# A change to a kernel

A Trainium2 kernel in raw Bass. Each change is traced through the code before it is run; then its result is given, and at the end why.

## The inputs

From the reference program:

~~~python
kernel_name = 'mk_flamingo_gated_d4_seqx_r8_16d327'
~~~

The reference program's inputs, by name, type and shape:

~~~text
x: float32 [4, 512, 128]
ctx_1024: float32 [4, 77, 128]
mask_SxS2_bk0: bool [512, 77]
mask_BxS2_ik0: int32 [4, 77]
mask_BxS2_if1: int32 [4, 77]
g_xattn: float32 [4]
g_ffn: float32 [4]
L0_xattn_Wq: float32 [128, 128]
L0_xattn_bq: float32 [128]
L0_xattn_Wk: float32 [128, 128]
L0_xattn_bk: float32 [128]
L0_xattn_Wv: float32 [128, 128]
L0_xattn_bv: float32 [128]
L0_xattn_Wo: float32 [128, 128]
L0_xattn_bo: float32 [128]
L0_ffn_Win: float32 [128, 64]
L0_ffn_bin_: float32 [64]
L0_ffn_W1: float32 [64, 16]
L0_ffn_b1: float32 [64, 16]
L0_ffn_W2: float32 [64, 16]
L0_ffn_b2: float32 [64]
L0_ffn_Wout: float32 [64, 128]
L0_ffn_bout: float32 [128]
L1_xattn_Wq: float32 [128, 128]
L1_xattn_bq: float32 [128]
L1_xattn_Wk: float32 [128, 128]
L1_xattn_bk: float32 [128]
L1_xattn_Wv: float32 [128, 128]
L1_xattn_bv: float32 [128]
L1_xattn_Wo: float32 [128, 128]
L1_xattn_bo: float32 [128]
L1_xattn_w1: float32 [64, 3]
L1_xattn_b1: float32 [64]
L1_xattn_w2: float32 [64, 64]
L1_xattn_b2: float32 [64]
L1_xattn_w3: float32 [1, 64]
L1_xattn_b3: float32 [1]
L1_ffn_router_w: float32 [128, 4]
L1_ffn_router_b: float32 [4]
L1_ffn_w1: float32 [4, 128, 512]
L1_ffn_w3: float32 [4, 128, 512]
L1_ffn_w2: float32 [4, 512, 128]
L2_xattn_Wq: float32 [128, 128]
L2_xattn_bq: float32 [128]
L2_xattn_Wk: float32 [128, 128]
L2_xattn_bk: float32 [128]
L2_xattn_Wv: float32 [128, 128]
L2_xattn_bv: float32 [128]
L2_xattn_Wo: float32 [128, 128]
L2_xattn_bo: float32 [128]
L2_ffn_gate_w: float32 [8, 128]
L2_ffn_rms_w: float32 [128]
L2_ffn_W1: float32 [8, 352, 128]
L2_ffn_W2: float32 [8, 352, 128]
L2_ffn_W3: float32 [8, 128, 352]
L3_xattn_W: float32 [128, 128]
L3_xattn_diagonal: float32 [128]
L3_ffn_W_experts: float32 [8, 128, 128]
L3_ffn_b_experts: float32 [8, 128]
L3_ffn_W_router: float32 [8, 128]
L3_ffn_b_router: float32 [8]
~~~

## The kernel

This version passes the check below. Parts that the changes do not touch are left out, as marked.

~~~python
import math
from contextlib import ExitStack
from itertools import chain
import concourse.bass as bass
from concourse import mybir
F32 = mybir.dt.float32
F32R = mybir.dt.float32r
BF16 = mybir.dt.bfloat16
ALU = mybir.AluOpType
ACT = mybir.ActivationFunctionType
AX = mybir.AxisListType
P = 128
T = 4
N = P * T
B = 4
STREAMS = 4
SIDES = 2
S2 = 77
S2E = S2 + S2 % 2
H = 16
HD = 8
G = 4
J = H // G
ROOT = float(HD) ** -0.5
OFF = float(2.0 ** 100)
PAD = -3.0e38
LOG_T_MIN, LOG_T_MAX = math.log(0.1), math.log(10.0)
LN_EPS = 1e-5
RMS_EPS = 1e-6
LAYERS = 4
ATTENTIONS = 3 * STREAMS
LAG = 2
# ... lines 33 to 35 left out
F2 = 352
MOE3 = 8
EMAX = 8
QK = 96
LG = 16
M0, I0 = 64, 16
C0 = M0 * I0 // P
def kind(u):
    half, i = u
    if half == "A" and i >= ATTENTIONS:
        return "F3" if (i - ATTENTIONS) % 2 else "A3"
    return half + str(i // STREAMS)
def stream(u):
    half, i = u
    return (i - ATTENTIONS) // 2 if half == "A" and i >= ATTENTIONS else i % STREAMS
def side(u):
    return SIDES if u[0] == "A" else u[1] % SIDES
def source(u):
    half, i = u
    if half == "F":
        return ("A", i)
    if i >= ATTENTIONS:
        return ("A", i - 1) if kind(u) == "F3" else ("F", ATTENTIONS - STREAMS + stream(u))
    return ("F", i - STREAMS) if i >= STREAMS else None
def merged(a, f):
    out, done = [], {"A": 0.0, "F": 0.0}
    todo = {"A": [w / sum(a) for w in a], "F": [w / sum(f) for w in f]}
    while todo["A"] or todo["F"]:
        half = "A" if not todo["F"] or (todo["A"] and done["A"] <= done["F"]) else "F"
        done[half] += todo[half].pop(0)
        out.append(half)
    return out
def pieces(width):
    return [(o, min(P, width - o)) for o in range(0, width, P)]
class Signal:
    def __init__(self, sem, seen, counts, name):
        self.sem, self.counts = sem, counts.setdefault(name, {})
        self.seen, self.total = seen.get(name, {}), 0
    def up(self, *key, by=1):
        self.total += by
        self.counts[key] = self.total
        return (self.sem, by)
    def at(self, *key):
        return (self.sem, self.seen[key] if self.seen else 1)
def build(nc, a, out, seen, counts):
    with ExitStack() as ctx:
        sems = []
        def sb(name, shape, dt=F32):
            return ctx.enter_context(nc.sbuf_tensor(name, shape, dt))
        def sig(name):
            s = ctx.enter_context(nc.semaphore(name))
            sems.append(s)
            return Signal(s, seen, counts, name)
        bank = [ctx.enter_context(nc.psum_tensor(f"bank{i}", [P, 512], F32)) for i in range(8)]
# ... lines 90 to 101 left out
        Wv = [sb(f"Wv{l}", [P, P]) for l in range(3)]
# ... lines 103 to 123 left out
        m2_rms = sb("m2_rms", [P, 1])
# ... lines 125 to 133 left out
        KT = sb("KT", [QK + H, H, S2], F32R)
        VP = sb("VP", [S2, H, 32])
        lg = [sb(f"lg{s}", [P, T, LG]) for s in range(SIDES + 1)]
        x = [sb(f"x{b}", [P, T, P]) for b in range(STREAMS)]
        mk = [sb(f"mk{b}", [S2, 4]) for b in range(STREAMS)]
# ... lines 139 to 144 left out
        with ExitStack() as pro:
            def tmp(name, shape, dt=F32):
                return pro.enter_context(nc.sbuf_tensor(name, shape, dt))
# ... lines 148 to 165 left out
            NCH = MOE2 * F2 // P
# ... lines 167 to 190 left out
            def grouped(load, items):
                row, width = [], 0
                for src, dst in items:
                    k = src.shape[0]
                    if row and (width + k > 512):
                        groups.append((load, row))
                        row, width = [], 0
                    row.append((src, dst, width))
                    width += k
                groups.append((load, row))
            def split_parts(load, nat, w, count=NCH):
                grouped(load, [(nat[:, c, :], [part[:, c * P:(c + 1) * P] for part in w]) for c in range(count)])
                return list(range(len(groups) - -(-count // 4), len(groups)))
# ... lines 204 to 218 left out
            def kept(i):
                return (keptA if i % 2 and i not in split else keptD).at(i)
# ... lines 221 to 270 left out
            def _(act):
# ... lines 272 to 283 left out
                for i, (_, row) in enumerate(groups):
                    if i == first_turn:
                        act.wait_ge(*landed["m1"].at("all"))
                        for raw, w in ((raw_w1, m1_w1), (raw_w3, m1_w3)):
                            act.activation(w[0][:], raw, ACT.Copy).then_inc(*keptA.up("m1", w[0].name))
                    if i == m2_last:
                        act.wait_ge(*m1_low.at("m1_w3"))
# ... lines 291 to 307 left out
            def _(pool):
# ... lines 309 to 320 left out
                pool.affine_select(out=quad_b[:], in_=quad[:], compare_op=ALU.is_ge, fill=0.0, base=0,
                                   pattern=[[-32, 4], [-HD, J]], channel_multiplier=1).then_inc(*const.up("quad_low"))
                pool.wait_ge(*const.at("quad_low"))
                pool.affine_select(out=quad[:], in_=quad_b[:], compare_op=ALU.is_ge, fill=0.0, base=HD - 1,
                                   pattern=[[32, 4], [HD, J]], channel_multiplier=-1).then_inc(*const.up("quad"))
                for b in range(STREAMS):
                    pool.memset(ctxn[b][:, P:P + 1], 1.0)
# ... lines 328 to 451 left out
def main(nc, a, out, v):
    ctx, sb, sig, bank = v["ctx"], v["sb"], v["sig"], v["bank"]
    ident, identb = v["ident"], v["identb"]
    quad, hmask, ones, onesb, minus_half, gates_col = (v[n] for n in (
        "quad", "hmask", "ones", "onesb", "minus_half", "gates_col"))
    WqR, WkR, Wv, Wo, bo, ones_r, bcol, W3x, diag = (v[n] for n in (
        "WqR", "WkR", "Wv", "Wo", "bo", "ones_r", "bcol", "W3x", "diag"))
    t_w1b, t_b1, t_b2, t_w2T, t_w3, t_b3 = (v[n] for n in ("t_w1b", "t_b1", "t_b2", "t_w2T", "t_w3", "t_b3"))
    f0_in, f0_out, f0_cols, f0_bias = (v[n] for n in ("f0_in", "f0_out", "f0_cols", "f0_bias"))
    mask_q, mask_k = v["mask_q"], v["mask_k"]
    router = {"F1": (v["m1_router"], v["m1_rb"], MOE1), "F2": (v["m2_router"], None, MOE2),
              "F3": (v["m3_router"], v["m3_rb"], MOE3)}
    KT, VP, lg, pk = (v[n] for n in ("KT", "VP", "lg", "pk"))
    m1_w1, m1_w3, m1_w2, m2_w1, m2_w2, m2_w3, m2_rms, m3_w, m3_b = (v[n] for n in (
        "m1_w1", "m1_w3", "m1_w2", "m2_w1", "m2_w2", "m2_w3", "m2_rms", "m3_w", "m3_b"))
    def two(name, shape, dt=F32):
        return [sb(f"{name}{s}", shape, dt) for s in range(SIDES)]
    def three(name, shape, dt=F32):
        return [sb(f"{name}{s}", shape, dt) for s in range(SIDES + 1)]
    def each(name, shape, dt=F32):
        return [sb(f"{name}{b}", shape, dt) for b in range(STREAMS)]
    x, ctxn, mk, mr, x2p = (v[n] for n in ("x", "ctxn", "mk", "mr", "x2p"))
    in_x, in_ctx, masks_ready = (v[n] for n in ("in_x", "in_ctx", "masks_ready"))
    ctxT = each("ctxT", [P, S2])
    xfa = sb("xfa", [P, N])
    xff = two("xff", [P, N]) + [xfa]
    xna, xnf = sb("xna", [P, T, P]), sb("xnf", [P, T, P])
    stats = {"A": [sb("stats_a", [P, T, 6])] * (SIDES + 1), "F": two("stats_f", [P, T, 6])}
    mv = {"A": [sb("mv_a", [P, T, 2])] * (SIDES + 1), "F": two("mv_f", [P, T, 2])}
    rstd = {"A": [sb("rstd_a", [P, 4, T])] * (SIDES + 1), "F": two("rstd_f", [P, 4, T])}
# ... lines 482 to 486 left out
    xf_lo = [q[:, 1, :] for q in parts] + [Qs[:, 2, :]]
    gT = xfa[0:MOE3, :]
    nm = sb("nm", [P, T, H])
    ksum = sb("ksum", [P, G])
# ... lines 491 to 499 left out
    NPT = 5
    PTs = sb("PTs", [P, NPT, N])
    PT = [PTs[:, i, :] for i in range(NPT)]
# ... lines 503 to 512 left out
    Z = sb("Z", [P, 2, T, H])
# ... lines 514 to 518 left out
    (ctx_turned, ctx_ready, row_stats, mean_var, rstd_ready, x_normal,
     x_turned, xf_ready, xf_high, xf_low, x_done) = (sig(n) for n in (
        "ctx_turned ctx_ready row_stats mean_var rstd_ready x_normal "
        "x_turned xf_ready xf_high xf_low x_done").split())
    (k_psum, k_high, k_low, keys_ready, v_psum,
     values_ready, q_psum, q_high, q_low) = (sig(n) for n in (
        "k_psum k_high k_low keys_ready v_psum "
        "values_ready q_psum q_high q_low").split())
    (block_psum, maxima, maxima_turned, maxima_ready, block_less_max,
     block_exp, block_squared, temp_vector, temp_psum, temp_scalar) = (sig(n) for n in (
        "block_psum maxima maxima_turned maxima_ready block_less_max "
        "block_exp block_squared temp_vector temp_psum temp_scalar").split())
    (scores_psum, probs_ready, out_psum, out_kept, out_turned, out_divided,
     att_turned, attT_ready, x1_parts, x2_relu, x3_inverse) = (sig(n) for n in (
        "scores_psum probs_ready out_psum out_kept out_turned out_divided "
        "att_turned attT_ready x1_parts x2_relu x3_inverse").split())
    (logits_psum, logits_vector, logits_less_max, gates_exp, gates_turned,
     gates_ready) = (sig(n) for n in (
        "logits_psum logits_vector logits_less_max gates_exp gates_turned "
        "gates_ready").split())
    (chunk_psum, chunk_act, chunk_silu, chunk_ready, ffn_psum,
     oT_ready, result_psum, stored) = (sig(n) for n in (
        "chunk_psum chunk_act chunk_silu chunk_ready ffn_psum "
        "oT_ready result_psum stored").split())
    ov = out.rearrange("s (p t) d -> s p t d", t=T)
    MHA = ("A0", "A1", "A2")
    NS = T * G
    chunks = {"F1": [(e, i, o, m) for e in range(MOE1) for i, (o, m) in enumerate(pieces(F1))],
              "F2": [(e, i, o, m) for e in range(MOE2) for i, (o, m) in enumerate(pieces(F2))]}
    Q0 = 5
    S0 = Q0 + G
    S1 = S0 + NS
    RING = (1, 0, 2, 3)
    TURN = (4, 5)
    LATE = 2
    def ends_expert(k, n):
        return n + 1 == len(chunks[k]) or chunks[k][n + 1][0] > chunks[k][n][0]
    E3 = 4
    tiles = [(t, e) for t in range(T) for e in range(0, MOE3, E3)]
    def last_use(w):
        return result_psum.at(w) if kind(w) == "F0" else ffn_psum.at(w, "end")
    def by_dve(n):
        return n % 2 == 1
    def steps_pre(k):
        if k in MHA:
            return S1 + (13 if k == "A1" else 3)
        return {"F0": 5, "A3": 12}.get(k, 11)
    def steps_body(k):
        if k in MHA:
            return H + 1
        return {"A3": 3, "F0": 2 * (C0 + 1), "F3": len(tiles)}.get(k) or 3 * (len(chunks[k]) + LATE)
    def steps_tail(k):
        return 7 if k in MHA else 2 if k == "F0" else 0
    def weights_a(u):
        k = kind(u)
        if k in MHA:
            block, after = (1.8, 0.8) if k == "A1" else (0.5, 0.6)
            return [1.0] * S0 + [block] * NS + [after] * (steps_pre(k) - S1) + [0.75] * steps_body(k) + [0.6] * steps_tail(k)
        return [1.0] * (steps_pre(k) + steps_body(k))
    def steps_f(u):
        return steps_body(kind(u)) + steps_tail(kind(u))
    def weights_f(u):
        k = kind(u)
        if k == "F0":
            return [0.9, 0.9] * (C0 + 1) + [1.0] * steps_tail(k)
        return [0.7, 0.7, 1.1] * len(chunks[k]) + [0.1, 0.1, 1.1] * LATE
    beside = [[i + LAG] for i in range(ATTENTIONS - LAG)] + [[12, 13, 14, 15], [16, 17]]
    def turns():
        yield from "A" * len(weights_a(("A", 0)))
        yield from merged(weights_a(("A", 1)), [1.0] * steps_pre("F0"))
        for i in range(ATTENTIONS):
            yield from merged([w for j in beside[i] for w in weights_a(("A", j))], weights_f(("F", i)))
        for j in (18, 19):
            yield from "A" * len(weights_a(("A", j)))
    ORDER = list(turns())
    def ups():
        place, last, held = {(("F", 0), "x"): 6}, 4, None
        for i in range(ATTENTIONS):
            u, w = ("F", i), ("F", i + 1)
            n, m, sent = steps_f(u), 0 if i + 1 == ATTENTIONS else steps_pre(kind(w)), 0
            for at in range(n):
                if kind(u) in chunks and at % 3 == 0 and at // 3 < len(chunks[kind(u)]):
                    last = 10 - (held or last)
                    place[u, at // 3] = last
                while sent < m and (sent + 1) * n <= (at + 1) * m:
                    if sent in (3, 5):
                        held = 10 - last if kind(u) in chunks else 6
                        place[w, "x" if sent == 3 else "logits"] = held
                    if sent in (4, 6):
                        held = None
                    sent += 1
        return place
    UP = ups()
    def run(pre, body, tail):
        def attention():
            for i in range(ATTENTIONS + 2 * STREAMS):
                u = ("A", i)
                yield from chain(pre(u), body(u), tail(u))
        def feed_forward():
            yield from pre(("F", 0))
            for i in range(ATTENTIONS):
                u, n = ("F", i), steps_f(("F", i))
                last = i + 1 == ATTENTIONS
                m, ahead = (0, iter(())) if last else (steps_pre(kind(("F", i + 1))), pre(("F", i + 1)))
                sent = 0
                for at, _ in enumerate(chain(body(u), tail(u))):
                    while sent < m and (sent + 1) * n <= (at + 1) * m:
                        next(ahead)
                        sent += 1
                    yield
                assert sent == m and at + 1 == n and next(ahead, None) is None
        tracks = {"A": attention(), "F": feed_forward()}
        for half in ORDER:
            next(tracks[half])
        assert all(next(t, None) is None for t in tracks.values())
    with nc.Block() as block:
        @block.sync
        def _(sp):
            for b in range(STREAMS):
                sp.wait_ge(*x_done.at(("A", ATTENTIONS + 2 * b + 1)))
                sp.dma_start(ov[b], x[b][:]).then_inc(*stored.up(b, by=16))
            sp.wait_ge(*stored.at(STREAMS - 1))
        @block.gpsimd
        def _(pool):
            def pre(u):
                half, s, k, b = u[0], side(u), kind(u), stream(u)
                pool.wait_ge(*mean_var.at(u))
                pool.tensor_scalar_add(rstd[half][s][:, 0, :], mv[half][s][:, :, 1], LN_EPS).then_inc(*rstd_ready.up(u, "eps"))
                pool.wait_ge(*rstd_ready.at(u, "eps"))
                pool.tensor_tensor(rstd[half][s][:, 1, :], rstd[half][s][:, 0, :], minus_half[:], ALU.pow).then_inc(*rstd_ready.up(u))
                if k == "F2":
                    pool.wait_ge(*rstd_ready.at(u))
                    pool.tensor_tensor(rstd[half][s][:, 2, :], rstd[half][s][:, 1, :], rstd[half][s][:, 1, :], ALU.mult).then_inc(*rstd_ready.up(u, "sq"))
                    pool.wait_ge(*rstd_ready.at(u, "sq"))
                    pool.tensor_tensor(rstd[half][s][:, 2, :], rstd[half][s][:, 2, :], mv[half][s][:, :, 1], ALU.mult).then_inc(*rstd_ready.up(u, "ms"))
                    pool.wait_ge(*rstd_ready.at(u, "ms"))
                    pool.tensor_scalar_add(rstd[half][s][:, 2, :], rstd[half][s][:, 2, :], RMS_EPS).then_inc(*rstd_ready.up(u, "ms_eps"))
                    pool.wait_ge(*rstd_ready.at(u, "ms_eps"))
                    pool.tensor_tensor(rstd[half][s][:, 3, :], rstd[half][s][:, 2, :], minus_half[:], ALU.pow).then_inc(*rstd_ready.up(u, "rms"))
                for i in range(steps_pre(k)):
                    if k == "A1" and S0 + 3 <= i < S1 + 3:
                        n = i - S0 - 3
                        pool.wait_ge(*block_exp.at(u, n))
                        if n >= 4:
                            pool.wait_ge(*temp_vector.at(u, "sums", n - 4))
                        pool.tensor_tensor(Eq[:, n % 4, :], Eb[:, n % 4, :], Eb[:, n % 4, :], ALU.mult).then_inc(*block_squared.up(u, n))
                    yield
            def body(u):
                for _ in range(steps_body(kind(u))):
                    yield
            def tail(u):
                for _ in range(steps_tail(kind(u))):
                    yield
            run(pre, body, tail)
        @block.scalar
        def _(act):
            def copy_out(u, g):
                act.wait_ge(*out_psum.at(u, g))
                if g >= 2:
                    act.wait_ge(*out_turned.at(u, g - 2))
                elif g == 0 and u[1]:
                    act.wait_ge(*result_psum.at(("A", u[1] - 1)))
                act.activation(Os[:, g % 2, :], bank[2 + g % 2][:], ACT.Copy).then_inc(*out_kept.up(u, g))
            def pre(u):
                half, s, k, b = u[0], side(u), kind(u), stream(u)
                l = int(k[1])
                def normalized():
                    act.wait_ge(*x_turned.at(u, T - 1))
                    act.activation((xfa if half == "A" else xff[s])[:], bank[2 if half == "A" else UP[u, "x"]][:], ACT.Copy, scale=m2_rms[:, 0:1] if k == "F2" else 1.0) \
                        .then_inc(*xf_ready.up(u))
                for i in range(steps_pre(k)):
                    if k in MHA:
                        if i == 1 and k == "A0":
                            act.wait_ge(*ctx_turned.at(b))
                            act.activation(ctxT[b][:], bank[1][:, 0:S2], ACT.Copy).then_inc(*ctx_ready.up(b))
                        if i == 3:
                            if u[1]:
                                act.wait_ge(*keys_ready.at(("A", u[1] - 1), J - 1))
                            act.wait_ge(*k_psum.at(u))
                            for g in range(G):
                                act.activation(Ksp[:, g, :].bitcast(F32R), bank[0][0:QK, g * S2:(g + 1) * S2], ACT.Identity,
                                               bias=bcol[0:QK, l, 1, g:g + 1],
                                               accum_out=ksum[0:QK, g:g + 1] if l == 1 else None).then_inc(*k_high.up(u, g))
                            act.wait_ge(*v_psum.at(u))
                            act.activation(VP[:, :, 0:HD],
                                           bank[1][0:S2, 0:P].rearrange("p (h d) -> p h d", d=HD), ACT.Copy,
                                           scale=mk[b][:, 1:2] if l == 2 else 1.0).then_inc(*values_ready.up(u))
                        if i == 4:
                            normalized()
                        if Q0 < i <= Q0 + G:
                            g = i - Q0 - 1
                            act.wait_ge(*q_psum.at(u, g))
                            act.activation(Qs[0:QK, g, :], bank[RING[g % 4]][0:QK, :], ACT.Identity, bias=bcol[0:QK, l, 0, g:g + 1],
                                           accum_out=qsum[0:QK, g:g + 1] if l == 1 else None).then_inc(*q_high.up(u, g))
                        if l == 1 and S0 + 2 <= i < S1 + 2:
                            n = i - S0 - 2
                            t, g = n // G, n % G
                            act.wait_ge(*block_less_max.at(u, n))
                            if n >= 4:
                                act.wait_ge(*temp_vector.at(u, "sums", n - 4))
                            if by_dve(n):
                                op = act.activation(Eb[:, n % 4, :], Eb[:, n % 4, :], ACT.Exp, scale=ROOT)
                            for j in range(0 if by_dve(n) else J):
                                op = act.activation(Eb[:, n % 4, j * S2:(j + 1) * S2],
                                                    bank[RING[(G + n) % 4]][:, j * S2:(j + 1) * S2], ACT.Exp, scale=ROOT,
                                                    bias=nms[:, t, g * J + j:g * J + j + 1],
                                                    accum_out=Z[:, 0, t, g * J + j:g * J + j + 1])
                            op.then_inc(*block_exp.up(u, n))
                        if i == S1 + 2:
                            act.wait_ge(*maxima_turned.at(u))
                            for g in range(G):
                                act.activation(Qs[QK:QK + H, g, :], bank[3][QK:QK + H, :], ACT.Copy).then_inc(*maxima_ready.up(u, g))
                        if i == S1 + 6:
                            act.wait_ge(*temp_psum.at(u, 0))
                            act.activation(hid[:, 0, :], bank[0][0:64, 0:H], ACT.Gelu, bias=t_b1[:, 0:1]).then_inc(*temp_scalar.up(u, 0))
                        if i == S1 + 8:
                            act.wait_ge(*temp_psum.at(u, 1))
                            act.activation(hid[:, 1, :], bank[1][0:64, 0:H], ACT.Gelu, bias=t_b2[:, 0:1]).then_inc(*temp_scalar.up(u, 1))
                        if i == S1 + 11:
                            act.wait_ge(*temp_vector.at(u, "clip"))
                            act.activation(invt[:, 1, :], invt[:, 0, :], ACT.Exp, scale=-1.0).then_inc(*temp_scalar.up(u, 2))
                    elif i == 4:
                        normalized()
                        if k == "A3":
                            act.wait_ge(*q_psum.at(u, 1))
                            act.activation(x2r[:], bank[1][:, 0:S2], ACT.Relu).then_inc(*x2_relu.up(u))
                    elif k == "A3":
                        if i == 6:
                            act.wait_ge(*q_psum.at(u, 0))
                            act.activation(x1r[0], bank[0][:], ACT.Relu).then_inc(*q_high.up(u, 0))
                        if i == 11:
                            act.wait_ge(*maxima_turned.at(u))
                            act.activation(nmT3, bank[2][0:1, :], ACT.Copy).then_inc(*maxima_ready.up(u))
                    elif k in router:
                        E = router[k][2]
                        if i == 5:
                            act.wait_ge(*xf_ready.at(u))
                            act.activation(xf_hi[s], xff[s][:], ACT.Copy).then_inc(*xf_high.up(u))
                        if i == 7:
                            act.wait_ge(*logits_less_max.at(u))
                            act.activation(gw[s][:, :, 0:E], gw[s][:, :, 0:E], ACT.Exp).then_inc(*gates_exp.up(u))
                        if i == 10 and k == "F3":
                            act.wait_ge(*xf_low.at(u))
                            act.wait_ge(*gates_turned.at(u))
                            act.activation(gT, bank[2][0:E, :], ACT.Copy).then_inc(*gates_ready.up(u))
                    yield
            def body(u):
                half, s, k, b = u[0], side(u), kind(u), stream(u)
                l = int(k[1])
                if k in MHA:
                    for h in range(H):
                        act.wait_ge(*scores_psum.at(u, h))
                        if h >= NPT:
                            act.wait_ge(*out_psum.at(u, (h - NPT) // J))
                        if l == 1:
                            act.wait_ge(*temp_vector.at(u, "invt"))
                        act.activation(PT[h % NPT][0:S2, :], bank[h % 2][0:S2, :], ACT.Exp,
                                       scale=invt[:, 2, h:h + 1] if l == 1 else ROOT,
                                       bias=mk[b][:, 2:3] if l == 2 else 0.0).then_inc(*probs_ready.up(u, h))
                        if h % J == 0 and h:
                            copy_out(u, h // J - 1)
                        yield
                    yield
                    return
                if k == "A3":
                    act.wait_ge(*scores_psum.at(u, 0))
                    act.activation(PT[0][0:S2, :], bank[0][0:S2, :], ACT.Exp, bias=mk[b][:, 3:4]).then_inc(*probs_ready.up(u, 0))
                    yield
                    yield
                    yield
                    return
                def room_in(n):
                    if n >= 3:
                        act.wait_ge(*ffn_psum.at(u, n - 3))
                    elif n == 0 and u[1]:
                        act.wait_ge(*last_use(("F", u[1] - 1)))
                if k == "F0":
                    for c in range(C0):
                        yield
                        act.wait_ge(*chunk_psum.at(u, c))
                        room_in(c)
                        act.activation(hb[c % 3], bank[TURN[c % 2]][:], ACT.Relu, scale=f0_cols[:, 0, c:c + 1],
                                       bias=f0_cols[:, 1, c:c + 1]).then_inc(*chunk_act.up(u, c))
                        yield
                    yield
                    yield
                if k in chunks:
                    for n, (e, i, o, m) in enumerate(chunks[k]):
                        yield
                        act.wait_ge(*chunk_psum.at(u, n, "up"))
                        room_in(n)
                        act.activation(hb[n % 3][0:m, :], bank[UP[u, n]][0:m, :], ACT.Tanh, scale=0.5).then_inc(*chunk_act.up(u, n))
                        yield
                        yield
                    for _ in range(3 * LATE):
                        yield
                if k == "F3":
                    for _ in tiles:
                        yield
            def tail(u):
                k = kind(u)
                for i in range(steps_tail(k)):
                    if k in MHA and i == 0:
                        copy_out(u, G - 1)
                    if k in MHA and i == 4:
                        act.wait_ge(*att_turned.at(u))
                        act.activation(attT, bank[2][:], ACT.Copy).then_inc(*attT_ready.up(u))
                    if k == "F0" and i == 0:
                        act.wait_ge(*ffn_psum.at(u, "end"))
                        act.activation(oT, bank[7][:], ACT.Identity, bias=f0_bias[:, 0:1]) \
                            .then_inc(*oT_ready.up(u))
                    yield
            run(pre, body, tail)
        @block.vector
        def _(dve):
            def divide(u, g):
                dve.wait_ge(*out_turned.at(u, g))
                if g == 0 and u[1]:
                    dve.wait_ge(*att_turned.at(("A", u[1] - 1)))
                turned = bank[2 + g % 2][:].rearrange("p (t j c) -> p t j c", t=T, j=J)
                dve.reciprocal(rden[:, g], turned[:, :, :, HD]).then_inc(*out_divided.up(u, g, "inv"))
                dve.wait_ge(*out_divided.at(u, g, "inv"))
                dve.tensor_tensor(att[:, :, 32 * g:32 * g + 32].rearrange("p t (j d) -> p t j d", d=HD),
                                  turned[:, :, :, 0:HD], rden[:, g].unsqueeze(3).to_broadcast([P, T, J, HD]),
                                  ALU.mult).then_inc(*out_divided.up(u, g))
            def pre(u):
                half, s, k, b = u[0], side(u), kind(u), stream(u)
                l = int(k[1])
                def statistics():
                    if source(u) is None:
                        dve.wait_ge(*in_x[b].at("all"))
                    else:
                        dve.wait_ge(*x_done.at(source(u)))
                    for t in range(T):
                        dve.bn_stats(stats[half][s][:, t, :], x[b][:, t, :]).then_inc(*row_stats.up(u, t))
                    for t in range(T):
                        dve.wait_ge(*row_stats.at(u, t))
                        op = dve.bn_aggr(mv[half][s][:, t, :], stats[half][s][:, t, :])
                    op.then_inc(*mean_var.up(u))
# ... lines 858 to 879 left out
                    dve.tensor_copy(lg[s][:, :, 0:E], bank[2 if half == "A" else UP[u, "logits"]][:, 0:T * E].rearrange("p (t e) -> p t e", e=E)) \
# ... lines 881 to 915 left out
                for i in range(steps_pre(k)):
# ... lines 917 to 920 left out
                    if k in MHA:
# ... lines 922 to 927 left out
                        if i == 5:
                            dve.wait_ge(*v_psum.at(u))
                            dve.wait_ge(*masks_ready.at("all", b))
                            dve.tensor_copy(VP[:, :, HD:HD + 1],
# ... lines 932 to 944 left out
                        if S0 < i <= S1:
# ... lines 946 to 948 left out
                            dve.tensor_reduce(nm[:, t, J * g:J * g + J],
                                              bank[RING[(G + n) % 4]][:, 0:J * S2].rearrange("p (h k) -> p h k", k=S2),
                                              AX.X, ALU.max, negate=True).then_inc(*maxima.up(u, n))
                        if l == 1 and S0 + 4 <= i < S1 + 4:
                            n = i - S0 - 4
# ... lines 954 to 975 left out
                        if i == S1 + 4:
                            dve.wait_ge(*temp_vector.at(u, "sums", NS - 1))
                            dve.reciprocal(nms[:], Z[:, 0]).then_inc(*temp_vector.up(u, "inv"))
                            dve.tensor_reduce(feat[:, 1, :], nm[:].rearrange("p t h -> p h t"), AX.X, ALU.add)
# ... lines 980 to 1003 left out
                    elif k == "A3":
# ... lines 1005 to 1016 left out
                        if i == 9:
                            dve.wait_ge(*block_psum.at(u, 0))
                            dve.tensor_reduce(nm3[:], bank[1][:, 0:T * S2E].rearrange("p (t k) -> p t k", k=S2E)[:, :, 0:S2], AX.X, ALU.max,
                                              negate=True).then_inc(*maxima.up(u, 0))
                    elif k in router:
                        E = router[k][2]
                        if i == 6:
                            two_largest(E)
                            if True:
                                dve.wait_ge(*xf_high.at(u))
                                dve.tensor_tensor(xf_lo[s], xff[s][:], xf_hi[s].bitcast(F32), ALU.subtract).then_inc(*xf_low.up(u))
                        if i == 8:
                            weigh_experts(E)
                    yield
            def body(u):
                half, s, k, b = u[0], side(u), kind(u), stream(u)
                l = int(k[1])
# ... lines 1034 to 1059 left out
                if k == "F0":
                    for _ in range(steps_body(k)):
                        yield
                def gated(e):
                    dve.wait_ge(*ffn_psum.at(u, "expert", e))
                    for t in range(T):
                        op = dve.scalar_tensor_tensor(out=x[b][:, t, :], in0=bank[7][:, t * P:(t + 1) * P], scalar=gw[s][:, t, e:e + 1],
                                                      in1=x[b][:, t, :], op0=ALU.mult, op1=ALU.add)
                    op.then_inc(*x_done.up(*((u,) if e + 1 == router[k][2] else (u, e))))
                if k in chunks:
                    todo = chunks[k]
                    def gate(n):
                        m = todo[n][3]
                        h = hb[n % 3][0:m, :]
                        dve.wait_ge(*chunk_silu.at(u, n))
                        dve.wait_ge(*chunk_psum.at(u, n))
                        dve.tensor_tensor(h, h, bank[TURN[1]][0:m, :], ALU.mult).then_inc(*chunk_ready.up(u, n))
                    for n in range(len(todo) + LATE):
                        yield
                        yield
                        if n < len(todo):
                            e, i, o, m = todo[n]
                            h = hb[n % 3][0:m, :]
                            dve.wait_ge(*chunk_act.at(u, n))
                            dve.scalar_tensor_tensor(out=h, in0=h, scalar=1.0, in1=bank[UP[u, n]][0:m, :], op0=ALU.add, op1=ALU.mult) \
                                .then_inc(*chunk_silu.up(u, n))
                            gate(n)
                        if n >= LATE and ends_expert(k, n - LATE):
                            gated(todo[n - LATE][0])
                        yield
                if k == "F3":
                    dve.wait_ge(*ffn_psum.at(u, "bias"))
                    dve.tensor_tensor(x[b][:].rearrange("p t d -> p (t d)"), bank[3][:],
                                      x[b][:].rearrange("p t d -> p (t d)"), ALU.add).then_inc(*x_done.up(u, "bias"))
                    dve.wait_ge(*x_done.at(u, "bias"))
                    for n, (t, e) in enumerate(tiles):
                        dve.wait_ge(*chunk_psum.at(u, n))
                        for j in range(E3):
# ... lines 1098 to 1103 left out
                    x_done.counts[(u,)] = x_done.counts[(u, T - 1, MOE3 - 1)]
            def tail(u):
                half, s, k, b = u[0], side(u), kind(u), stream(u)
                for i in range(steps_tail(k)):
                    if k in MHA and i == 2:
                        divide(u, G - 1)
                    if i == steps_tail(k) - 1:
                        l = int(k[1])
                        dve.wait_ge(*result_psum.at(u))
                        dve.scalar_tensor_tensor(out=x[b][:].rearrange("p t d -> p (t d)"), in0=bank[3 if half == "A" else 4][:],
                                                 scalar=gates_col[:, 0 if k[0] == "A" else 1, l:l + 1],
                                                 in1=x[b][:].rearrange("p t d -> p (t d)"), op0=ALU.mult, op1=ALU.add) \
                            .then_inc(*x_done.up(u))
                    yield
            run(pre, body, tail)
        @block.tensor
        def _(pe):
            reader = {}
            def free(b):
                if b in reader:
                    signal, *key = reader[b]
                    pe.wait_ge(*signal.at(*key))
            def busy(times):
                for _ in range(times):
                    pe.matmul(bank[7][:, 0:T * S2], identb[:], mask_q[:].rearrange("p t k -> p (t k)"), start=True, stop=True)
            def turn(u, g):
                free(2 + g % 2)
                pe.wait_ge(*out_kept.at(u, g))
                for t in range(T):
                    op = pe.transpose(bank[2 + g % 2][:, t * P:(t + 1) * P], Os[:, g % 2, t * P:(t + 1) * P], ident[:])
                op.then_inc(*out_turned.up(u, g))
                reader[2 + g % 2] = (out_divided, u, g)
            def pre(u):
                half, s, k, y = u[0], side(u), kind(u), stream(u)
                l = int(k[1])
                c, xn, xf = (2, xna, xfa) if half == "A" else (UP[u, "x"], xnf, xff[s])
                def transpose_x():
                    free(c)
                    for t in range(T):
                        pe.wait_ge(*(x_normal.at(u, t, "y") if k == "F2" else x_normal.at(u, t)))
                        pe.transpose(bank[c][:, t * P:(t + 1) * P], xn[:, t, :], ident[:]).then_inc(*x_turned.up(u, t))
                    reader[c] = (xf_ready, u)
                alone = half == "A" and y == STREAMS - 1 and k in ("A3", "F3")
                for i in range(steps_pre(k)):
                    if alone and i > 3:
                        if k == "A3" and i == 4:
                            free(7)
                        busy(4)
                    if k in MHA:
                        if i == 0 and k == "A0":
                            pe.wait_ge(*in_ctx[y].at("all"))
                            free(1)
                            pe.transpose(bank[1][:, 0:S2], ctxn[y][:, 0:P], ident[0:S2, 0:S2]).then_inc(*ctx_turned.up(y))
                            reader[1] = (ctx_ready, y)
                        if i == 2:
                            free(0)
                            pe.wait_ge(*ctx_ready.at(y))
                            for g in range(G):
                                op = pe.matmul(bank[0][0:QK, g * S2:(g + 1) * S2], WkR[l][:, g, :], ctxT[y][:], start=True, stop=True)
                            op.then_inc(*k_psum.up(u))
                            reader[0] = (k_low, u, G - 1)
                            free(1)
                            pe.matmul(bank[1][0:S2, 0:P], ctxT[y][:], Wv[l][:], start=True, stop=True).then_inc(*v_psum.up(u))
                            reader[1] = (values_ready, u)
                        if i == 3:
                            transpose_x()
                        if Q0 <= i < S0:
                            g = i - Q0
                            b = RING[g % 4]
                            pe.wait_ge(*xf_ready.at(u))
                            free(b)
                            pe.matmul(bank[b][0:QK, :], WqR[l][:, g, :], xf[:], start=True, stop=True).then_inc(*q_psum.up(u, g))
                            reader[b] = (q_low, u, g)
                        if S0 <= i < S1:
                            n = i - S0
                            t, g = n // G, n % G
                            b = RING[(G + n) % 4]
                            free(b)
                            if n == 0:
                                pe.wait_ge(*keys_ready.at(u, J - 1))
                            if n < G:
                                pe.wait_ge(*q_low.at(u, g))
                            dst = bank[b][:, 0:J * S2]
                            op = pe.matmul(dst, Qs[0:QK, g, t * P:(t + 1) * P],
                                           KT[0:QK, J * g:J * g + J, :].rearrange("p h k -> p (h k)"),
                                           start=True, stop=l == 1)
                            if l == 0:
                                op = pe.matmul(dst, identb[:], mask_q[:, t:t + 1, :].to_broadcast([P, J, S2]),
                                               start=False, stop=True)
                            if l == 2:
                                pe.wait_ge(*masks_ready.at("all", y))
                                op = pe.matmul(dst, onesb[:], mr[y][0:1, 0:1, 0:S2].to_broadcast([1, J, S2]),
                                               start=False, stop=True)
                            op.then_inc(*block_psum.up(u, n))
                            reader[b] = (maxima, u, n) if l != 1 else (block_less_max, u, n) if by_dve(n) else (block_exp, u, n)
                        if i == S1 + 1:
                            pe.wait_ge(*maxima.at(u, NS - 1))
                            free(3)
                            for t in range(T):
                                op = pe.matmul(bank[3][QK:QK + H, t * P:(t + 1) * P], nm[:, t, :], ident[:],
                                               start=True, stop=True, tile_position=(0, QK))
                            op.then_inc(*maxima_turned.up(u))
                            reader[3] = (maxima_ready, u, G - 1)
                        if i == S1 + 5:
                            free(0)
                            pe.wait_ge(*temp_vector.at(u, "feat"))
                            for f in range(3):
                                op = pe.matmul(bank[0][0:64, 0:H], t_w1b[:, f, :], feat[:, f, :], start=f == 0, stop=f == 2)
                            op.then_inc(*temp_psum.up(u, 0))
                        if i == S1 + 7:
                            free(1)
                            pe.wait_ge(*temp_scalar.at(u, 0))
                            pe.matmul(bank[1][0:64, 0:H], t_w2T[:], hid[:, 0, :], start=True, stop=True).then_inc(*temp_psum.up(u, 1))
                        if i == S1 + 9:
                            pe.wait_ge(*temp_scalar.at(u, 1))
                            pe.matmul(bank[0][0:S2, 0:H], t_w3[:, 0:1].to_broadcast([64, S2]), hid[:, 1, :],
                                      start=True, stop=True).then_inc(*temp_psum.up(u, 2))
                            reader[0] = (temp_vector, u, "low")
                            reader[1] = (temp_scalar, u, 1)
                    elif i == 3:
                        transpose_x()
                        if k == "A3":
                            free(1)
                            pe.matmul(bank[1][:, 0:S2], W3x[:], ctxT[y][:], start=True, stop=True).then_inc(*q_psum.up(u, 1))
                            reader[1] = (x2_relu, u)
                    elif k == "A3":
                        if i == 5:
                            free(0)
                            pe.wait_ge(*xf_ready.at(u))
                            pe.matmul(bank[0][:], W3x[:], xf[:], start=True, stop=True).then_inc(*q_psum.up(u, 0))
                            reader[0] = (x1_parts, u, "low")
                        if i == 8:
# ... lines 1236 to 1238 left out
                            pe.matmul(bank[1][:, 0:T * S2E], onesb[:], mr[y][0:1, 1:2, :].to_broadcast([1, T, S2E]),
                                      start=True, stop=False)
                            for t in range(T):
                                for p1, p2 in ((1, 0), (0, 1), (0, 0)):
# ... lines 1243 to 1253 left out
                    elif k in router:
                        w, b, E = router[k]
                        if i == 5:
                            c = 2 if half == "A" else UP[u, "logits"]
                            free(c)
                            pe.wait_ge(*xf_ready.at(u))
                            if b is not None:
                                pe.matmul(bank[c][:, 0:T * E], ones[0:1, 0:P], b[0:1, None, :].to_broadcast([1, T, E]),
                                          start=True, stop=False)
                            for t in range(T):
                                op = pe.matmul(bank[c][:, t * E:(t + 1) * E], xf[:, t * P:(t + 1) * P], w[:],
                                               start=b is None, stop=b is None or t == T - 1)
                            op.then_inc(*logits_psum.up(u))
                            reader[c] = (logits_vector, u, "logits")
                        if i == 9 and k == "F3":
                            free(c)
                            pe.wait_ge(*logits_vector.at(u, "whole"))
# ... lines 1271 to 1274 left out
                    yield
            def body(u):
                half, s, k, y = u[0], side(u), kind(u), stream(u)
                l = int(k[1])
                if k in MHA:
                    def weigh(g):
                        free(2 + g % 2)
                        for j in range(J):
                            h = g * J + j
                            pe.wait_ge(*probs_ready.at(u, h))
                            op = pe.matmul(bank[2 + g % 2][32 * j:32 * j + 32, :], VP[:, h, :], PT[h % NPT][0:S2, :],
                                           start=True, stop=True, tile_position=(0, 32 * j))
                        op.then_inc(*out_psum.up(u, g))
                        reader[2 + g % 2] = (out_kept, u, g)
                    def scores(h):
                        if u[1] < LAG:
                            busy(2)
                        b = h % 2
                        free(b)
                        dst = bank[b][0:S2, :]
                        if l == 0:
                            pe.matmul(dst, identb[0:S2, 0:S2], mask_k[:], start=True, stop=False)
                        pe.wait_ge(*maxima_ready.at(u, h // J))
                        pe.matmul(dst, KT[:, h, :], Qs[0:QK + H, h // J, :], start=l != 0, stop=True).then_inc(*scores_psum.up(u, h))
                        reader[b] = (probs_ready, u, h)
                    scores(0)
# ... lines 1301 to 1311 left out
                if k == "A3":
                    free(0)
                    pe.wait_ge(*maxima_ready.at(u))
                    for p2, p1 in ((1, 0), (0, 1), (0, 0)):
                        pe.matmul(bank[0][0:S2, :], x2p[:, p2, 0:S2], x1r[p1], start=(p2, p1) == (1, 0), stop=False)
                    pe.matmul(bank[0][0:S2, :], ones_r[0:1, 0:S2], nmT3, start=False, stop=True).then_inc(*scores_psum.up(u, 0))
                    reader[0] = (probs_ready, u, 0)
                    yield
# ... lines 1320 to 1332 left out
                    def down(c):
                        if c == 0:
                            free(7)
                        pe.wait_ge(*chunk_act.at(u, c))
                        pe.matmul(bank[7][:], f0_out[:, c, :], hb[c % 3], start=c == 0, stop=c == C0 - 1) \
                            .then_inc(*ffn_psum.up(u, c))
# ... lines 1339 to 1356 left out
                    def exact(dst, w_hi, w_lo, x_hi, x_lo):
                        pe.matmul(dst, w_lo, x_hi, start=True, stop=False)
                        pe.matmul(dst, w_hi, x_hi, start=False, stop=False)
                        return pe.matmul(dst, w_hi, x_lo, start=False, stop=True)
# ... lines 1361 to 1399 left out
                if k == "F3":
# ... lines 1401 to 1407 left out
                    for n, (t, e) in enumerate(tiles):
# ... lines 1409 to 1415 left out
                        yield
            def tail(u):
                k = kind(u)
                l = int(k[1])
                for i in range(steps_tail(k)):
                    if k == "F0" and i == 1:
                        free(4)
                        pe.wait_ge(*oT_ready.at(u))
                        for t in range(T):
                            op = pe.transpose(bank[4][:, t * P:(t + 1) * P], oT[:, t * P:(t + 1) * P], ident[:])
                        op.then_inc(*result_psum.up(u))
                        reader[4] = (x_done, u)
                    if k in MHA and i == 1:
                        turn(u, G - 1)
                    if k in MHA and i == 3:
                        free(2)
                        pe.wait_ge(*out_divided.at(u, G - 1))
                        for t in range(T):
                            op = pe.transpose(bank[2][:, t * P:(t + 1) * P], att[:, t, :], ident[:])
                        op.then_inc(*att_turned.up(u))
                        reader[2] = (attT_ready, u)
                    if k in MHA and i == 5:
                        free(3)
                        pe.wait_ge(*attT_ready.at(u))
                        pe.matmul(bank[3][:], ones_r[:], bo[:, l:l + 1, :].to_broadcast([2, T, P]), start=True, stop=False)
                        for t in range(T):
                            op = pe.matmul(bank[3][:, t * P:(t + 1) * P], attT[:, t * P:(t + 1) * P], Wo[l][:],
                                           start=False, stop=t == T - 1)
                        op.then_inc(*result_psum.up(u))
                        reader[3] = (x_done, u)
                    yield
            run(pre, body, tail)
_INS = """x ctx_1024 mask_SxS2_bk0 mask_BxS2_ik0 mask_BxS2_if1 g_xattn g_ffn
# ... lines 1449 to 1456 left out
def kernel(**inputs):
# ... lines 1458 to 1461 left out
    def program(seen, counts):
        nc = _bacc.Bacc("TRN2", target_bir_lowering=False, num_devices=1)
        arrays, args = {}, {}
        for name in _INS:
            arr = _np.ascontiguousarray(inputs[name])
            arrays[f"in_{name}_dram"] = arr
            args[name] = nc.dram_tensor(f"in_{name}_dram", arr.shape, _mybir.dt.from_np(arr.dtype),
                                        kind="ExternalInput").ap()
        out = nc.dram_tensor("out_0_dram", (B, N, P), _mybir.dt.float32, kind="ExternalOutput").ap()
        build(nc, args, out, seen, counts)
        return nc, arrays
# ... lines 1473 to 1478 left out
~~~

## The check

Each version is built for the chip and then run in the instruction-level simulator with its race detector on. The run must end, and the outputs must be finite and agree with the reference within bounds. A version can fail by a data race, a semaphore race, a deadlock, NaN or inf, wrong values, a read of memory that it has not written, or a refusal by the build. The simulator fills memory that was never written with NaN and refuses most reads of bytes that still belong to an earlier tile.

## Change 1, to the kernel above

~~~diff
--- before.py
+++ after.py
@@ -550,6 +550,8 @@
     S1 = S0 + NS
     RING = (1, 0, 2, 3)
     TURN = (4, 5)
+    EARLY = 6
+    XA = {"A3": 2, "F3": 2}
     LATE = 2
     def ends_expert(k, n):
         return n + 1 == len(chunks[k]) or chunks[k][n + 1][0] > chunks[k][n][0]
@@ -573,7 +575,9 @@
         k = kind(u)
         if k in MHA:
             block, after = (1.8, 0.8) if k == "A1" else (0.5, 0.6)
-            return [1.0] * S0 + [block] * NS + [after] * (steps_pre(k) - S1) + [0.75] * steps_body(k) + [0.6] * steps_tail(k)
+            pre = [1.0] * S0 + [block] * NS + [after] * (steps_pre(k) - S1)
+            tail = [0.6] * steps_tail(k) if u[1] + 1 == ATTENTIONS else [0.5] * (steps_tail(k) + EARLY)
+            return pre[EARLY if u[1] else 0:] + [0.75] * steps_body(k) + tail
         return [1.0] * (steps_pre(k) + steps_body(k))
     def steps_f(u):
         return steps_body(kind(u)) + steps_tail(kind(u))
@@ -611,9 +615,15 @@
     UP = ups()
     def run(pre, body, tail):
         def attention():
+            ahead = pre(("A", 0))
             for i in range(ATTENTIONS + 2 * STREAMS):
-                u = ("A", i)
-                yield from chain(pre(u), body(u), tail(u))
+                yield from chain(ahead, body(("A", i)))
+                ahead = pre(("A", i + 1))
+                for at, _ in enumerate(tail(("A", i))):
+                    yield
+                    if i + 1 < ATTENTIONS and at < EARLY:
+                        next(ahead)
+                        yield
         def feed_forward():
             yield from pre(("F", 0))
             for i in range(ATTENTIONS):
@@ -684,7 +694,7 @@
                 l = int(k[1])
                 def normalized():
                     act.wait_ge(*x_turned.at(u, T - 1))
-                    act.activation((xfa if half == "A" else xff[s])[:], bank[2 if half == "A" else UP[u, "x"]][:], ACT.Copy, scale=m2_rms[:, 0:1] if k == "F2" else 1.0) \
+                    act.activation((xfa if half == "A" else xff[s])[:], bank[XA.get(k, 1) if half == "A" else UP[u, "x"]][:], ACT.Copy, scale=m2_rms[:, 0:1] if k == "F2" else 1.0) \
                         .then_inc(*xf_ready.up(u))
                 for i in range(steps_pre(k)):
                     if k in MHA:
@@ -701,7 +711,7 @@
                                                accum_out=ksum[0:QK, g:g + 1] if l == 1 else None).then_inc(*k_high.up(u, g))
                             act.wait_ge(*v_psum.at(u))
                             act.activation(VP[:, :, 0:HD],
-                                           bank[1][0:S2, 0:P].rearrange("p (h d) -> p h d", d=HD), ACT.Copy,
+                                           bank[0][0:S2, G * S2:G * S2 + P].rearrange("p (h d) -> p h d", d=HD), ACT.Copy,
                                            scale=mk[b][:, 1:2] if l == 2 else 1.0).then_inc(*values_ready.up(u))
                         if i == 4:
                             normalized()
@@ -1136,7 +1146,7 @@
             def pre(u):
                 half, s, k, y = u[0], side(u), kind(u), stream(u)
                 l = int(k[1])
-                c, xn, xf = (2, xna, xfa) if half == "A" else (UP[u, "x"], xnf, xff[s])
+                c, xn, xf = (XA.get(k, 1), xna, xfa) if half == "A" else (UP[u, "x"], xnf, xff[s])
                 def transpose_x():
                     free(c)
                     for t in range(T):
@@ -1158,13 +1168,12 @@
                         if i == 2:
                             free(0)
                             pe.wait_ge(*ctx_ready.at(y))
+                            pe.matmul(bank[0][0:S2, G * S2:G * S2 + P], ctxT[y][:], Wv[l][:], start=True, stop=True) \
+                                .then_inc(*v_psum.up(u))
                             for g in range(G):
                                 op = pe.matmul(bank[0][0:QK, g * S2:(g + 1) * S2], WkR[l][:, g, :], ctxT[y][:], start=True, stop=True)
                             op.then_inc(*k_psum.up(u))
                             reader[0] = (k_low, u, G - 1)
-                            free(1)
-                            pe.matmul(bank[1][0:S2, 0:P], ctxT[y][:], Wv[l][:], start=True, stop=True).then_inc(*v_psum.up(u))
-                            reader[1] = (values_ready, u)
                         if i == 3:
                             transpose_x()
                         if Q0 <= i < S0:
@@ -1172,6 +1181,8 @@
                             b = RING[g % 4]
                             pe.wait_ge(*xf_ready.at(u))
                             free(b)
+                            if b == 0:
+                                pe.wait_ge(*values_ready.at(u))
                             pe.matmul(bank[b][0:QK, :], WqR[l][:, g, :], xf[:], start=True, stop=True).then_inc(*q_psum.up(u, g))
                             reader[b] = (q_low, u, g)
                         if S0 <= i < S1:
~~~

### Trace

1. The diff in order.
   - Constants `EARLY = 6` and `XA = {"A3": 2, "F3": 2}`.
   - `weights_a`: drops 6 pre entries when `u[1]` is nonzero and adds 6 to each MHA tail except A11's.
   - `attention()`: interleaves the tail of A(i) with pre steps 0 to 5 of A(i+1).
   - ACT `normalized`: the MHA source bank moves from 2 to 1.
   - ACT values copy: reads bank 0 columns 308 to 435 instead of bank 1.
   - PE `c`: bank 1 for MHA.
   - PE step 2: V matmul moves into bank 0, ahead of K. `free(1)` and `reader[1] = (values_ready, u)` go.
   - PE q step: an added `values_ready` wait when `b == 0`.

2. Do the step counts agree? For A0, `weights_a` gives the full pre, 17 body entries and 7 + 6 = 13 tail entries. `attention()` yields t0 p0 t1 p1 ... t5 p5 t6, since `at < EARLY` fails at 6, which is 13. A1 to A10 have pre − 6, 17 and 13. A11 has pre − 6, 17 and 7, and `i + 1 < ATTENTIONS` is false at i = 11. A12 is an A3 and takes its full pre, with no tail entries. After i = 19, `pre(("A", 20))` is created and never advanced, so `kind` is not evaluated for it. The closing assertion holds.

3. Can data sources come too late? A(j+1) has source F(j−3) once j+1 ≥ 4. `beside` places F(j−3) next to A(j−1), so it is finished before A(j)'s window, in which p0 of A(j+1) now lies. A1's early part reads stream 1 from the input load. F(i) still depends on A(i), finished one window earlier. Streams j and j+1 are different `x` tensors, so the early statistics do not read what the A(j) tail updates.

4. Can the interleave form a cycle? PE order is t0 p0 t1 p1 t2 p2 t3 p3 t4 p4 t5 p5 t6. ACT p3 needs `k_psum` and `v_psum` from PE p2. PE p2 needs `ctx_ready` (ACT p1 or an earlier unit) and `free(0)`. ACT p4 needs `x_turned` from PE p3. ACT t4 needs `att_turned` from PE t3, which needs DVE t2, which needs PE t1, which needs ACT t0. Each edge points to an earlier place in the common order. Pool computes `rstd` at p0 after `mean_var`. The exact DVE step of the statistics and normalization is in left-out lines, but its order inside pre is unchanged.

5. Bank 0, V beside K. K takes four 77-column pieces, 0 to 307, partitions 0 to 95. V takes 308 to 435, partitions 0 to 76, within 512. V has `start=True`, then each K has `start=True`. The Trainium skill's PSUM page says such a start clears bits over the bank and written quadrants, not data. No matmul here accumulates later, so V's values stay. At p2 `free(0)` waits on `probs_ready` for h = 14, the last even head.

6. Is bank 0 overwritten before V is read? The next writer is q with g = 1 (`RING[1]` is 0) at step 6. It waits on `free(0)`, which is `k_low` for G−1, and on `values_ready.at(u)`. ACT waits for `k_psum`, copies K, then waits for `v_psum` and copies V. The last increment of `k_psum` is on the last K matmul, so PE has left the bank before ACT enters it.

7. May DVE read the low K parts while ACT reads V in bank 0? The DVE lines that increment `k_low` are left out. Reads do not alter bytes, though the PSUM page counts simultaneous reads by two engines as collisions. If DVE waits per g on `k_high`, the same overlap already exists with ACT's reads of pieces g+1 onward. Nothing printed decides it further; a small residue remains.

8. Bank 1. After the body its reader is `probs_ready` for h = 15. For A0 kinds, p0 frees it, writes the context transpose and records `ctx_ready`. At p3 `transpose_x` calls `free(1)`, writes 512 columns and records `xf_ready`. ACT reads `bank[XA.get(k, 1)]`, the same bank 1. At p5 q with g = 0 goes to `RING[0]`, bank 1, behind `xf_ready`. For A3 and F3 both sides resolve to bank 2, and A3's own use of bank 1 is unaffected.

9. Banks 2 and 3 in the tail. t1 turns group 3 into bank 3, t3 turns `att` in bank 2, t5 writes the result in bank 3. p0 to p5 touch only banks 0 and 1. Q with g = 2 at step 7 frees bank 2 through `attT_ready`; g = 3 at step 8 frees bank 3 through `x_done` of A(i), issued by DVE at t6. F units keep to banks 4 to 7.

10. SBUF written early. `VP` values at ACT p3: the last reader is PE `weigh(3)`, and ACT t0's `copy_out(u, 3)` waited on `out_psum` for 3. The `VP` denominator column at DVE p5 waits on `v_psum`; matmuls complete in program order per the tensor engine page, so `weigh(3)` is over. `KT` is refilled in left-out lines after K is available, which is later than `scores(15)` on PE. `xfa` at ACT p4: A(i)'s q matmuls ended, as ACT waited on each `q_psum`. `Qs` is first rewritten at step 6, after t6. `ksum` is consumed in A(i)'s own pre.

11. Does removing `reader[1] = (values_ready, u)` drop VP's read ordering? The new wait at g = 1 places `values_ready` on PE before any weigh. The DVE column precedes later `q_low` work in its queue, which PE waits on before the scores.

12. Do aliases break under the overlap? The definitions of `att`, `attT`, `Ksp` and `rden` are left out. `copy_out` for g = 0 waits on the previous `result_psum`, which fits `attT` living in `Os`; p0 to p5 do not write `Os`. If `att` shared `xna` or `Ksp` shared a tail buffer there would be a race, but no printed line shows that.

13. Are semaphore values stable? `xf_ready` stays on ACT, `v_psum`, `k_psum` and `x_turned` on PE, `rstd_ready` on Pool. Each count is rebuilt from the new issue order, and each of these has one incrementing engine.

14. The forecast is a pass. The riskiest new access is V in bank 0 against the g = 1 query matmul, closed by `pe.wait_ge(*values_ready.at(u))`. Remaining risk is a hidden alias or the ACT and DVE reads of bank 0, which would show as a race.

Verdict before the run: it passes the check (chance of passing: 77 in 100).

### Result

The version failed with a data race.

~~~text
PsumBankConflict: PSUM bank conflict (core 0): DVE READ(bank0) and the earlier Activation READ(bank0) both use PSUM bank 0, partitions 32-63, and nothing orders them: the earlier instruction is Activation instruction #89 and engine DVE is only synchronized with Activation instructions through #88.
Prior Instruction I-1007 : ACT Activation wait:S[v_psum]>=1 out=[dt.float32@VP_set:[[512, 77], [32, 16], [1, 8]]] in=[dt.float32@bank0_set+308:[[512, 77], [1, 128]], 0, 1, 0] func=ActivationFunctionType.Copy  update:S[values_ready]++1
Current Instruction I-3025 : DVE TensorScalarPtr wait:S[k_high]>=4 out=[dt.float32@Ksp_set+9856:[[308, 32], [1, 77]]] in=[dt.float32@bank0_set+16384:[[512, 32], [1, 77]], dt.float32@bcol_set+772:[[24, 32], [1, 1]], dt.float32@Ksp_set+9856:[[308, 32], [1, 77]]] op0=AluOpType.add reverse0=False op1=AluOpType.subtract reverse1=False apply_transpose=False is_tensor_scalar_addr=False is_scalar_tensor_tensor=True is_tensor_tensor_scan=False negate_second_output=False  update:S[k_low]++1
~~~

## Trying a fix

Step 7 named this pair and left it open. I-3025 reads bank 0 from partition 32 after `k_high` reaches 4; that orders ACT through #88. I-1007, #89, copies V from column 308 afterwards. V must be copied before `k_high` counts, yet after `k_psum`, which keeps PE out.

~~~diff
--- before.py
+++ after.py
@@ -706,12 +706,12 @@
                                 act.wait_ge(*keys_ready.at(("A", u[1] - 1), J - 1))
                             act.wait_ge(*k_psum.at(u))
+                            act.wait_ge(*v_psum.at(u))
+                            act.activation(VP[:, :, 0:HD],
+                                           bank[0][0:S2, G * S2:G * S2 + P].rearrange("p (h d) -> p h d", d=HD), ACT.Copy,
+                                           scale=mk[b][:, 1:2] if l == 2 else 1.0).then_inc(*values_ready.up(u))
                             for g in range(G):
                                 act.activation(Ksp[:, g, :].bitcast(F32R), bank[0][0:QK, g * S2:(g + 1) * S2], ACT.Identity,
                                                bias=bcol[0:QK, l, 1, g:g + 1],
                                                accum_out=ksum[0:QK, g:g + 1] if l == 1 else None).then_inc(*k_high.up(u, g))
-                            act.wait_ge(*v_psum.at(u))
-                            act.activation(VP[:, :, 0:HD],
-                                           bank[0][0:S2, G * S2:G * S2 + P].rearrange("p (h d) -> p h d", d=HD), ACT.Copy,
-                                           scale=mk[b][:, 1:2] if l == 2 else 1.0).then_inc(*values_ready.up(u))
                         if i == 4:
                             normalized()
~~~

The V copy now precedes all four `k_high` increments in ACT's queue, so the DVE wait for 4 covers it, and `k_psum` still precedes both reads of bank 0. No count changes, and no wait is lost. The message came at the first unit's `v_psum` count of 1, so an alias of `att`, `attT` or `rden` in left-out lines, met only when a tail overlaps the next pre, could still surface. Chance of passing: 77 in 100.

The patched version passed the check.

The pass confirms the new order and that no alias broke this check; the patched version was not run on a chip. It cures the fault. It gives up the overlap of the V copy with DVE's low-part reads, and K's copies queue behind V's. "V must be copied before `k_high` counts" is too strong: a DVE wait on `values_ready` would also order the pair. PE's added `values_ready` wait is now implied by `k_low`.

## Why change 1 failed

The rule that decides goes by bank and 32-partition quadrant, reads against reads included, so disjoint columns do not help; it is on the Trainium skill's PSUM page. Before the change the V copy read bank 1, which made its place after the K copies harmless.

A chip could be harmed too, if the two reads fell together in time: with access streams made to overlap, that page measured ScalarE-read with VectorE-read on one bank and quadrant as raising `PSUM_COLLISION` on 20 of 20 executes, and colliding readers mostly got wrong data.

The trace in hindsight. Step 7 found the right pair and then let it go. It granted that the page counts such reads as collisions, but set against this that "Reads do not alter bytes". That is true of the bank and no defence, since the same page says that colliding reads return wrong data. It then argued "If DVE waits per g on `k_high`, the same overlap already exists", an assumption about the wait. Since the kernel before the change passes under the same bank rule, its DVE reads of bank 0 had to be ordered after all four K copies. The message shows the same: I-3025 reads the first piece, from column 0, and waits for `k_high` to reach 4.

The printed code showed where to look. `reader[0] = (k_low, u, G - 1)` marks the `k_low` work as the last reader of bank 0, and in the failing version the V copy stands after the final `k_high` increment on ACT. The new `values_ready` wait is on PE only and orders nothing for DVE. Step 14 kept the pair as residue but named the PE overwrite as the riskiest access. Steps 2, 5 and 8 hold.

To carry over. When a result moves into a PSUM bank that is already in use, check that any two accesses there by different engines to the same 32-partition quadrant are ordered, even for disjoint columns and read against read. A semaphore raised before the added read does not cover it.
